# A change to a kernel

A Trainium2 kernel in raw Bass. Each change is traced through the code before it is run; then its result is given, and at the end why.

## The inputs

From the reference program:

~~~python
kernel_name = 'mk_conv_attn_hybrid_d2_conv_nchw128_r2_6cfd5d'
~~~

The reference program's inputs, by name, type and shape:

~~~text
x: float32 [2, 64, 32, 32]
L0_conv_Wq: float32 [64, 64]
L0_conv_bq: float32 [64]
L0_conv_Wk: float32 [64, 64]
L0_conv_bk: float32 [64]
L0_conv_Wv: float32 [64, 64]
L0_conv_bv: float32 [64]
L0_conv_Wo: float32 [64, 64]
L0_conv_bo: float32 [64]
L0_conv_gn_w: float32 [64]
L0_conv_gn_b: float32 [64]
L1_attn_v_matrix: float32 [4, 8, 1, 64, 64]
L1_attn_q_matrix: float32 [4, 8, 1, 64, 64]
L1_ffn_router_w: float32 [64, 8]
L1_ffn_router_b: float32 [8]
L1_ffn_expert_w: float32 [8, 64, 64]
L1_ffn_expert_b: float32 [8, 64]
~~~

## The kernel

This version passes the check below.

~~~python
from contextlib import ExitStack
import concourse.bass as bass
from concourse import mybir
ALU = mybir.AluOpType
ACT = mybir.ActivationFunctionType
AX_X = mybir.AxisListType.X
F32 = mybir.dt.float32
BF16 = mybir.dt.bfloat16
U32 = mybir.dt.uint32
P = 128
B = 2
C = 64
N = 1024
H = 8
DH = C // H
HG = 4
NG = H // HG
NH = 512
HALVES = N // NH
TT = N // P
QB = 256
QT = QB // P
BLOCKS = [(b, g, qb) for b in range(B) for g in range(NG) for qb in range(N // QB)]
UNITS = TT * len(BLOCKS)
PAIRS = HG // 2
VW = 32
LAYERS = 4
NHEAD = 8
E = 8
SCALE = float(DH) ** -0.5
EPS = 1e-5
PARTS = 3
STORED = PARTS + 2
PART_ROWS = DH * PARTS
ZERO_FROM = 64
MAX_ROW = 96
SCORE_ROWS = MAX_ROW + 3
WARM_COLS = 256
LEAD = 15
PV_LAG = 3
ST_BANKS = (4, 5, 6)
PV_BANK = 7
P_RING = 8
IN_REST = 10
PROJ_BANKS = (1, 3)
CEN_BANKS = (0, 2)
YT_BANKS = (6, 7, 0, 1)
GT_BANKS = (2, 5)
GB_BANKS = (3, 4, 5, 0, 1)
MOE_BANKS = (6, 7)
GB_LAG = 4
MOE = [(c, b, k) for c in range(2) for k in range(E // 2) for b in range(B)]
BY_POOL = [i for i in range(len(MOE)) if i % 3 == 1]
BY_DVE = [i for i in range(len(MOE)) if i not in BY_POOL]
SCALED = 6
def conv_attn_hybrid_kernel(nc, x, wqk, wv, wo, cols, bv_row, vt, q_pairs, router, expw, expb, rb_row, consts, cbf, ones, out):
    with ExitStack() as ctx:
        def sb(name, shape, dt=F32):
            return ctx.enter_context(nc.sbuf_tensor(name, shape, dt))
        def sem(name):
            return ctx.enter_context(nc.semaphore(name))
        parts_dram = nc.dram_tensor("parts_scratch", (B, STORED, P, N), BF16, kind="Internal").ap()
        max_dram = nc.dram_tensor("max_scratch", (len(BLOCKS), 3 * HG * QT, P), BF16, kind="Internal").ap()
        psum = ctx.enter_context(nc.psum_tensor("psum", [P, 8, 512], F32))
        cen2 = psum[:, 2:6, :].rearrange("p a (h n) -> p (a h) n", h=2)
        x_sb = sb("x_sb", [P, N])
        wqk_sb = sb("wqk_sb", [P, B, P])
        wv_sb = sb("wv_sb", [P, P])
        wo_sb = sb("wo_sb", [P, P])
        cols_sb = sb("cols_sb", [P, 4])
        bv_sb = sb("bv_sb", [P, P])
        vt_sb = sb("vt_sb", [P, LAYERS, 2, NHEAD // 2 * C])
        q_pair = sb("q_pair", [P, LAYERS, NHEAD // 2, C])
        rw_sb = sb("rw_sb", [P, B * E])
        expw_sb = sb("expw_sb", [P, E // 2, C])
        expb_sb = sb("expb_sb", [P, P])
        rb_sb = sb("rb_sb", [P, E])
        consts_sb = sb("consts_sb", [P, 6, P])
        eye2_sb = sb("eye2_sb", [P, C])
        ident, centre, neg_avg, avg, diag_mask, ident_n = (consts_sb[:, i, :] for i in range(6))
        weight_sb = sb("weight_sb", [P, E])
        cbf_sb = sb("cbf_sb", [P, 1 + B * E // 2, P], BF16)
        ident_bf = cbf_sb[:, 0, :]
        select = cbf_sb[:, 1:, :]
        part = [sb(f"part{i}", [P, B, N], BF16) for i in range(3)]
        rest = sb("rest", [P, B, N])
        warm = sb("warm", [P, 2])
        qop = sb("qop", [P, B, H, N], BF16)
        kop = sb("kop", [P, B, H, N], BF16)
        v_aug = sb("v_aug", [P, TT, B, H, VW])
        negmax = sb("negmax", [P, 2, HG * QT])
        max_rest = sb("max_rest", [P, 2, HG * QT])
        max_part = sb("max_part", [P, 2, 3, HG * QT], BF16)
        max_row = sb("max_row", [3 * HG * QT, 2, P], BF16)
        probs = sb("probs", [P, P_RING, HG, QB])
        o_sb = sb("o_sb", [P, 2, QB])
        rden = sb("rden", [P, 2, QT, HG])
        attn = sb("attn", [P, TT, B, C])
        spare_q = qop[:].rearrange("p b h n -> p (b h n)").bitcast(F32)
        y = spare_q[:, 0:2 * N].rearrange("p (t b u c) -> p t b u c", t=TT, b=B, u=2)
        yt2 = spare_q[:, 2 * N:4 * N].rearrange("p (b n) -> p b n", b=B)
        res = spare_q[:, 4 * N:5 * N]
        scaled = spare_q[:, 5 * N:5 * N + SCALED * NH].rearrange("p (i n) -> p i n", n=NH)
        spare = probs[:].rearrange("p u j n -> p (u j n)").rearrange("p (a n) -> p a n", n=N)
        aff, t1, z_t, t2 = (spare[:, i, :] for i in range(4))
        gate_copy = spare[:, 4, :].rearrange("p (i n) -> p i n", n=NH)
        z, sq = (spare[:, i, :].rearrange("p (t c) -> p t c", c=P) for i in (6, 7))
        attn_t = sb("attn_t", [P, N])
        bn = sb("bn", [P, 2, 6])
        mv = sb("mv", [P, 2])
        neg_mean, mean_b, diff, dev, grstd, gain, shift = (sb(n, [P, 1]) for n in ("neg_mean", "mean_b", "diff", "dev", "grstd", "gain", "shift"))
        ssq = sb("ssq", [P, TT * B])
        rstd = sb("rstd", [P, TT * B])
        var_eps = sb("var_eps", [P, TT * B])
        root = sb("root", [P, TT * B])
        newton = sb("newton", [P, TT * B])
        gram = sb("gram", [P, P])
        gv = sb("gv", [P, B, NHEAD // 2, C])
        w_l = sb("w_l", [P, P])
        u_l = sb("u_l", [P, P])
        tt_l = sb("tt_l", [P, P])
        tt_f = sb("tt_f", [P, P])
        cen_rw = sb("cen_rw", [P, P + B * E])
        lg = sb("lg", [P, TT * B, E])
        lg2 = sb("lg2", [P, TT * B, E])
        m1 = sb("m1", [P, TT * B])
        m2 = sb("m2", [P, TT * B])
        cand = sb("cand", [P, TT * B, E])
        pick = sb("pick", [P, TT * B])
        hot1 = sb("hot1", [P, TT * B, E])
        hot2 = sb("hot2", [P, TT * B, E])
        dlt = sb("dlt", [P, TT * B])
        ed = sb("ed", [P, TT * B])
        gate1 = sb("gate1", [P, TT * B])
        gate2 = sb("gate2", [P, TT * B])
        gates = sb("gates", [P, TT * B, E])
        gate_rest = sb("gate_rest", [P, TT * B, E])
        gate_part = sb("gate_part", [P, TT, P], BF16)
        gate_t = sb("gate_t", [P, N], BF16)
        expb_part = sb("expb_part", [P, 3, P], BF16)
        expb_rest = sb("expb_rest", [P, P])
        names = (
            "warm in_x in_qk in_c in_v in_ident in_rest zeroed_q zeroed_q1 zeroed_k zeroed_v v_ready qk_full part_h part_r part_m part_l v_full "
            "slot_full slot_free st_full exp_done pv_done o_copied out_written pool_chain max_split max_out "
            "dve_chain proj_full crw_full crw_ready mean_ready mean_full dev_ready var_full "
            "aff_ready affine_done t1_ready cen1_full sq1_ready z_ready gram0_full zt_full zt_ready gv_full gv_act gv_dve "
            "m_full w_ready u_full u_ready tt_full tt_ready gram_full gram_ready attn2_full t2_ready cen2_full sq2_ready "
            "y_ready yt_full yt_ready logits_read delta_ready exp2_ready gates_ready gate_zeroed gate_split gt_full "
            "gt_ready var_ready root_ready rstd_ready gt_ready2 gb_full gb_copied scaled_dve scaled_pool moe_done out_done expb_split").split()
        S = {n: sem(n) for n in names}
        ops_ready = [[sem(f"ops_ready{b}{g}") for g in range(NG)] for b in range(B)]
        mrow_in = [sem(f"mrow_in{i}") for i in range(2)]
        N_OPS = 2 * PARTS
        parts_out = [sem(f"parts_out{b}") for b in range(B)]
        jobs_at = {}
        EARLY = TT * (len(BLOCKS) - 2) + PV_LAG + 3
        for u in range(-LEAD, UNITS + 8):
            v = u + LEAD
            jobs = []
            if 0 <= v < UNITS:
                blk, k = divmod(v, TT)
                jobs.append(("max", blk, k // QT, k % QT))
            if v >= TT + 2 and (v - 2) % TT == 0 and (v - 2) // TT <= len(BLOCKS):
                jobs.append(("max_t", (v - 2) // TT - 1, 0, 0))
            w = u - PV_LAG - 1
            if w >= TT and w % TT == 0 and w // TT <= len(BLOCKS):
                jobs.append(("out_t", w // TT - 1, 0, 0))
            if u == EARLY:
                jobs.append(("attn_t", 0, 0, 0))
            if u == UNITS + PV_LAG + 2:
                jobs.append(("attn_t", 1, 0, 0))
            jobs_at[u] = jobs
        SLOT_JOBS = [j for u in range(-LEAD, UNITS + 8) for j in jobs_at[u]]
        def jobs_until(kind, blk):
            return max(r for r, job in enumerate(SLOT_JOBS) if job[:2] == (kind, blk)) + 1
        block = ctx.enter_context(nc.Block())
        @block.sync
        def _(sp):
            sp.dma_start(x_sb[:], x).then_inc(S["in_x"], 16)
            sp.dma_start(cols_sb[:], cols).then_inc(S["in_qk"], 16)
            sp.dma_start(wqk_sb[:], wqk).then_inc(S["in_qk"], 16)
            sp.dma_start(wv_sb[:], wv).then_inc(S["in_v"], 16)
            sp.dma_start(bv_sb[:], bv_row).then_inc(S["in_v"], 16)
            sp.dma_start(cbf_sb[:], cbf.rearrange("p (a n) -> p a n", n=P)).then_inc(S["in_c"], 16)
            sp.dma_start(kop[MAX_ROW:SCORE_ROWS, :, :, :], ones).then_inc(S["in_c"], 16)
            sp.wait_ge(S["zeroed_q"], 1)
            sp.wait_ge(S["zeroed_k"], 1)
            def store_parts(b):
                for i, name in enumerate(("part_h", "part_m", "part_l")):
                    sp.wait_ge(S[name], HALVES * (b + 1))
                    for stored in range(i, STORED, PARTS):
                        sp.dma_start(parts_dram[b, stored, :, :], part[i][:, b, :]).then_inc(parts_out[b], 16)
            def operands(b, g):
                sp.wait_ge(parts_out[b], 16 * STORED)
                sp.wait_ge(S["zeroed_k"], b + 1)
                sp.wait_ge(S["zeroed_q1" if b else "zeroed_q"], 1)
                rows = parts_dram[b].rearrange("s (d w h) n -> (s d) w (h n)", d=DH, w=2)
                at_g = slice(g * HG * N, (g + 1) * HG * N)
                for r in range(PARTS):
                    to = slice(r * PART_ROWS, (r + 1) * PART_ROWS)
                    sp.dma_start(qop[to, b, g * HG:(g + 1) * HG, :],
                                 rows[0:PART_ROWS, 0, at_g]).then_inc(ops_ready[b][g], 16)
                    sp.dma_start(kop[to, b, g * HG:(g + 1) * HG, :],
                                 rows[r * DH:r * DH + PART_ROWS, 1, at_g]).then_inc(ops_ready[b][g], 16)
            def max_rows(i):
                b, g, qb = BLOCKS[i]
                sp.wait_ge(S["slot_free"], jobs_until("max_t", i))
                sp.dma_start(max_dram[i], max_row[:, i % 2, :]).then_inc(S["max_out"], 16)
                sp.wait_ge(S["max_out"], 16 * (i + 1))
                sp.dma_start(qop[MAX_ROW:SCORE_ROWS, b, g * HG:(g + 1) * HG, qb * QB:(qb + 1) * QB],
                             max_dram[i].rearrange("(s j t) n -> s j (t n)", s=PARTS, j=HG)).then_inc(mrow_in[i % 2], 16)
            store_parts(0)
            operands(0, 0)
            max_rows(0)
            operands(0, 1)
            max_rows(1)
            sp.dma_start(consts_sb[:], consts[:, 0:6 * P].rearrange("p (a n) -> p a n", n=P)).then_inc(S["in_ident"], 16)
            store_parts(1)
            max_rows(2)
            operands(1, 0)
            max_rows(3)
            operands(1, 1)
            max_rows(4)
            for at, source in ((weight_sb[:], consts[:, 6 * P:6 * P + E]), (cen_rw[:, 0:P], consts[:, P:2 * P]),
                               (rw_sb[:], router), (wo_sb[:], wo), (expw_sb[:], expw), (expb_sb[:], expb),
                               (rb_sb[:], rb_row),
                               (eye2_sb[:], consts[:, 6 * P + E:])):
                sp.dma_start(at, source).then_inc(S["in_rest"], 16)
            max_rows(5)
            sp.dma_start(vt_sb[:], vt).then_inc(S["in_rest"], 16)
            sp.dma_start(q_pair[:], q_pairs).then_inc(S["in_rest"], 16)
            for i in range(6, len(BLOCKS)):
                max_rows(i)
            for c in range(2):
                sp.wait_ge(S["out_done"], c + 1)
                sp.dma_start(out[:, c * NH:(c + 1) * NH], res[:, c * NH:(c + 1) * NH]).then_inc(S["out_written"], 16)
            sp.wait_ge(S["out_written"], 32)
        @block.tensor
        def _(pe):
            pe.wait_ge(S["in_x"], 16)
            pe.wait_ge(S["in_qk"], 32)
            for i in range(B * HALVES):
                b, hf = divmod(i, HALVES)
                nc.tensor.matmul(psum[:, 4 + i, :], wqk_sb[:, b, :], x_sb[:, hf * NH:(hf + 1) * NH],
                                 start=True, stop=True).then_inc(S["qk_full"], 1)
            pe.wait_ge(S["in_v"], 32)
            for t in range(TT):
                last = nc.tensor.matmul(psum[:, 2 + t // 4, (t % 4) * P:(t % 4 + 1) * P], x_sb[:, t * P:(t + 1) * P],
                                        wv_sb[:], start=True, stop=True, skip_group_check=True)
            last.then_inc(S["v_full"], 1)
            slot = [0]
            def fill_slot(job):
                kind, blk, j, t = job
                r = slot[0]
                slot[0] += 1
                if r >= 2:
                    pe.wait_ge(S["slot_free"], r - 1)
                b, g, qb = BLOCKS[blk]
                if kind == "max":
                    if j == 0 and t == 0:
                        pe.wait_ge(ops_ready[b][g], 16 * N_OPS)
                    if r == 1:
                        pe.wait_ge(S["v_ready"], 1)
                    q = qop[0:MAX_ROW, b, g * HG + j, qb * QB + t * P:qb * QB + (t + 1) * P]
                    for c in range(2):
                        last = nc.tensor.matmul(psum[:, 2 * (r % 2) + c, :], q,
                                                kop[0:MAX_ROW, b, g * HG + j, c * NH:(c + 1) * NH], start=True, stop=True)
                elif kind == "max_t":
                    pe.wait_ge(S["max_split"], blk + 1)
                    pe.wait_ge(S["in_c"], 32)
                    dst = psum[0:3 * HG * QT, 2 * (r % 2), 0:P // 2].bitcast(BF16)
                    last = nc.tensor.transpose(dst, max_part[:, blk % 2, :, :], ident_bf)
                elif kind == "attn_t":
                    pe.wait_ge(S["slot_free"], r)
                    for q in range(TT // 2):
                        last = nc.tensor.transpose(psum[:, 2 * (r % 2), q * P:(q + 1) * P],
                                                   attn[:, blk * TT // 2 + q, :, :], ident)
                else:
                    pe.wait_ge(S["o_copied"], blk + 1)
                    pe.wait_ge(S["in_ident"], 16)
                    for q in range(QT):
                        last = nc.tensor.transpose(psum[:, 2 * (r % 2), q * P:(q + 1) * P],
                                                   o_sb[:, blk % 2, q * P:(q + 1) * P], ident)
                last.then_inc(S["slot_full"], 1)
            def scores(u, pair):
                blk, mt = divmod(u, TT)
                b, g, qb = BLOCKS[blk]
                s = PAIRS * u + pair
                if mt == 0 and pair == 0:
                    pe.wait_ge(mrow_in[blk % 2], 16 * (blk // 2 + 1))
                if s >= len(ST_BANKS):
                    pe.wait_ge(S["exp_done"], s - len(ST_BANKS) + 1)
                elif s == 0:
                    pe.wait_ge(S["in_c"], 32)
                    pe.wait_ge(S["part_r"], B * HALVES)
                for i in range(2):
                    h = g * HG + 2 * pair + i
                    last = nc.tensor.matmul(psum[:, ST_BANKS[s % len(ST_BANKS)], i * QB:(i + 1) * QB],
                                            kop[0:SCORE_ROWS, b, h, mt * P:(mt + 1) * P],
                                            qop[0:SCORE_ROWS, b, h, qb * QB:(qb + 1) * QB],
                                            start=True, stop=True, skip_group_check=True)
                last.then_inc(S["st_full"], 1)
            def values(u):
                blk, mt = divmod(u, TT)
                b, g, qb = BLOCKS[blk]
                pe.wait_ge(S["exp_done"], PAIRS * (u + 1))
                if mt == 0 and blk:
                    pe.wait_ge(S["o_copied"], blk)
                if u == 0:
                    pe.wait_ge(S["v_ready"], 1)
                for j in range(HG):
                    last = nc.tensor.matmul(psum[j * VW:(j + 1) * VW, PV_BANK, 0:QB], v_aug[:, mt, b, g * HG + j, :],
                                            probs[:, u % P_RING, j, :], start=mt == 0, stop=mt == TT - 1,
                                            skip_group_check=True)
                last.then_inc(S["pv_done"], 1)
            def keep_warm(n, bank):
                for _ in range(n):
                    nc.tensor.matmul(psum[:, bank, 0:WARM_COLS], ident_bf, cbf_sb[:, 1:1 + WARM_COLS // P, :],
                                     start=True, stop=True, skip_group_check=True)
            def project(c):
                pe.wait_ge(S["slot_free"], jobs_until("attn_t", c))
                if c == 0:
                    pe.wait_ge(S["in_rest"], 16 * IN_REST)
                nc.tensor.matmul(psum[:, PROJ_BANKS[c], :], wo_sb[:], attn_t[:, c * NH:(c + 1) * NH],
                                 start=True, stop=True).then_inc(S["proj_full"], 1)
            for u in range(-LEAD, UNITS + 8):
                jobs = list(jobs_at[u])
                if u == EARLY + 2:
                    project(0)
                late = len(jobs_at.get(u - 1, ())) > 1
                if 0 <= u < UNITS:
                    scores(u, 0)
                if jobs and not late:
                    fill_slot(jobs.pop(0))
                if 0 <= u < UNITS:
                    scores(u, 1)
                if jobs and not late:
                    fill_slot(jobs.pop(0))
                if 0 <= u - PV_LAG < UNITS:
                    values(u - PV_LAG)
                while jobs:
                    fill_slot(jobs.pop(0))
            keep_warm(6, PV_BANK)
            project(1)
            nc.tensor.matmul(psum[:, 6, 0:B * E], centre, rw_sb[:], start=True, stop=True).then_inc(S["crw_full"], 1)
            keep_warm(10, PV_BANK)
            pe.wait_ge(S["mean_ready"], 1)
            nc.tensor.matmul(psum[:, 4, 0:1], neg_avg, mean_b[:], start=True, stop=True).then_inc(S["mean_full"], 1)
            keep_warm(7, PV_BANK)
            pe.wait_ge(S["dev_ready"], 1)
            nc.tensor.matmul(psum[:, 5, 0:1], avg, dev[:], start=True, stop=True).then_inc(S["var_full"], 1)
            keep_warm(22, PV_BANK)
            for c in range(2):
                pe.wait_ge(S["t1_ready"], c + 1)
                for t in range(4 * c, 4 * c + 4):
                    last = nc.tensor.matmul(psum[:, CEN_BANKS[c], (t % 4) * P:(t % 4 + 1) * P], t1[:, t * P:(t + 1) * P], centre,
                                            start=True, stop=True, skip_group_check=True)
                last.then_inc(S["cen1_full"], 1)
            keep_warm(22, PV_BANK)
            for c in range(2):
                pe.wait_ge(S["z_ready"], c + 1)
                for t in range(4 * c, 4 * c + 4):
                    last = nc.tensor.matmul(psum[:, 6, 0:P], z[:, t, :], z[:, t, :], start=t == 0, stop=t == TT - 1)
            last.then_inc(S["gram0_full"], 1)
            for c in range(2):
                for t in range(4 * c, 4 * c + 4):
                    last = nc.tensor.transpose(psum[:, PROJ_BANKS[c], (t % 4) * P:(t % 4 + 1) * P], z[:, t, :], ident)
                last.then_inc(S["zt_full"], 1)
            for l in range(LAYERS):
                pe.wait_ge(S["gram_ready"], l + 1)
                if l:
                    pe.wait_ge(S["tt_ready"], l)
                for b in range(B):
                    for odd in range(2):
                        last = nc.tensor.matmul(psum[odd * C:(odd + 1) * C, (7, 5)[b], 0:NHEAD // 2 * C],
                                                gram[:, b * C:(b + 1) * C], vt_sb[:, l, odd, :],
                                                start=True, stop=True, skip_group_check=True)
                    last.then_inc(S["gv_full"], 1)
                nc.tensor.matmul(psum[:, 4, 0:C], ident_n, eye2_sb[:], start=True, stop=False, skip_group_check=True)
                for b in range(B):
                    pe.wait_ge(S[("gv_act", "gv_dve")[b]], l + 1)
                    for k in range(NHEAD // 2):
                        last = nc.tensor.matmul(psum[b * C:(b + 1) * C, 4, 0:C], q_pair[:, l, k, :], gv[:, b, k, :],
                                                start=False, stop=k == NHEAD // 2 - 1, skip_group_check=True)
                last.then_inc(S["m_full"], 1)
                pe.wait_ge(S["w_ready"], l + 1)
                if l < LAYERS - 1:
                    nc.tensor.matmul(psum[:, 6, 0:P], gram[:], w_l[:], start=True, stop=True).then_inc(S["u_full"], 1)
                    nc.tensor.matmul(psum[:, 7, 0:P], w_l[:], tt_l[:] if l else ident,
                                     start=True, stop=True).then_inc(S["tt_full"], 1)
                    pe.wait_ge(S["u_ready"], l + 1)
                    nc.tensor.matmul(psum[:, 5, 0:P], w_l[:], u_l[:], start=True, stop=True).then_inc(S["gram_full"], 1)
                else:
                    nc.tensor.matmul(psum[:, 7, 0:P], tt_l[:], w_l[:], start=True, stop=True).then_inc(S["tt_full"], 1)
            pe.wait_ge(S["tt_ready"], LAYERS)
            pe.wait_ge(S["zt_ready"], 2)
            for c in range(2):
                nc.tensor.matmul(psum[:, c, :], tt_f[:], z_t[:, c * NH:(c + 1) * NH],
                                 start=True, stop=True).then_inc(S["attn2_full"], 1)
            pe.wait_ge(S["crw_ready"], 1)
            for c in range(2):
                pe.wait_ge(S["t2_ready"], c + 1)
                for t in range(4 * c, 4 * c + 4):
                    last = nc.tensor.matmul(cen2[:, t, 0:P + B * E], t2[:, t * P:(t + 1) * P], cen_rw[:],
                                            start=True, stop=True, skip_group_check=True)
                last.then_inc(S["cen2_full"], 1)
            keep_warm(46, YT_BANKS[3])
            for c in range(2):
                pe.wait_ge(S["y_ready"], c + 1)
                for b in range(B):
                    for t in range(4 * c, 4 * c + 4):
                        last = nc.tensor.transpose(psum[:, YT_BANKS[2 * c + b], (t % 4) * P:(t % 4 + 1) * P],
                                                   y[:, t, b, :, :], ident)
                    last.then_inc(S["yt_full"], 1)
            keep_warm(12, GT_BANKS[1])
            pe.wait_ge(S["logits_read"], 1)
            for c in range(2):
                pe.wait_ge(S["gate_split"], c + 1)
                for t in range(TT // 2):
                    last = nc.tensor.transpose(psum[:, GT_BANKS[c], t * P // 2:(t + 1) * P // 2].bitcast(BF16),
                                               gate_part[:, c * TT // 2 + t, :], ident_bf)
                last.then_inc(S["gt_full"], 1)
            pe.wait_ge(S["gt_ready"], 1)
            pe.wait_ge(S["gt_ready2"], 1)
            pe.wait_ge(S["expb_split"], 1)
            pe.wait_ge(S["yt_ready"], 4)
            for i in range(len(MOE) + GB_LAG):
                if i < len(MOE):
                    c, b, k = MOE[i]
                    r = i - len(GB_BANKS)
                    if r in BY_DVE:
                        pe.wait_ge(S["scaled_dve"], BY_DVE.index(r) + 1)
                    elif r >= 0:
                        pe.wait_ge(S["gb_copied"], BY_POOL.index(r) + 1)
                    nc.tensor.matmul(psum[:, GB_BANKS[i % len(GB_BANKS)], :], select[:, b * (E // 2) + k, :],
                                     gate_t[:, c * NH:(c + 1) * NH], start=True, stop=True).then_inc(S["gb_full"], 1)
                r = i - GB_LAG
                if r >= 0:
                    c, b, k = MOE[r]
                    if b == 0 and k == 0:
                        for s in range(3):
                            nc.tensor.matmul(psum[:, MOE_BANKS[c], :], expb_part[:, s, :],
                                             gate_t[:, c * NH:(c + 1) * NH], start=s == 0, stop=False,
                                             skip_group_check=True)
                    if r in BY_DVE:
                        pe.wait_ge(S["scaled_dve"], BY_DVE.index(r) + 1)
                    else:
                        pe.wait_ge(S["scaled_pool"], BY_POOL.index(r) + 1)
                    nc.tensor.matmul(psum[b * C:(b + 1) * C, MOE_BANKS[c], :], expw_sb[:, k, :],
                                     scaled[:, r % SCALED, :], start=False, stop=k == E // 2 - 1,
                                     skip_group_check=True).then_inc(S["moe_done"], 1)
        @block.gpsimd
        def _(pool):
            def zero(op, b):
                return nc.gpsimd.memset(op[ZERO_FROM:MAX_ROW, b, :, :].bitcast(U32), 0)
            zero(kop, 0).then_inc(S["zeroed_k"], 1)
            pool.wait_ge(S["zeroed_k"], 1)
            nc.gpsimd.memset(v_aug[:], 0.0).then_inc(S["pool_chain"], 1)
            pool.wait_ge(S["pool_chain"], 1)
            nc.gpsimd.memset(v_aug[:, :, :, :, DH:DH + 1], 1.0).then_inc(S["zeroed_v"], 1)
            pool.wait_ge(S["zeroed_v"], 1)
            zero(kop, 1).then_inc(S["zeroed_k"], 1)
            pool.wait_ge(S["zeroed_k"], 2)
            zero(qop, 1).then_inc(S["zeroed_q1"], 1)
            pool.wait_ge(S["zeroed_q1"], 1)
            chain = [1]
            def link(ins):
                chain[0] += 1
                ins.then_inc(S["pool_chain"], 1)
                pool.wait_ge(S["pool_chain"], chain[0])
            split_done = {}
            def split(first, parts, rest_, last_inc):
                link(nc.gpsimd.tensor_copy(parts[0], first))
                link(nc.gpsimd.tensor_tensor(rest_, first, parts[0], ALU.subtract))
                link(nc.gpsimd.tensor_copy(parts[1], rest_))
                nc.gpsimd.tensor_tensor(parts[2], rest_, parts[1], ALU.subtract).then_inc(S[last_inc], 1)
                split_done[last_inc] = split_done.get(last_inc, 0) + 1
                pool.wait_ge(S[last_inc], split_done[last_inc])
            for blk in range(len(BLOCKS)):
                pool.wait_ge(S["slot_free"], jobs_until("max", blk))
                if blk >= 2:
                    pool.wait_ge(S["slot_free"], jobs_until("max_t", blk - 2))
                i = blk % 2
                split(negmax[:, i, :], [max_part[:, i, s, :] for s in range(3)], max_rest[:, i, :], "max_split")
                if blk == 0:
                    nc.gpsimd.memset(gate_part[:].bitcast(U32), 0).then_inc(S["gate_zeroed"], 1)
                    pool.wait_ge(S["gate_zeroed"], 1)
                if blk == 10:
                    pool.wait_ge(S["in_rest"], 16 * IN_REST)
                    split(expb_sb[:], [expb_part[:, s, :] for s in range(3)], expb_rest[:], "expb_split")
            for n, i in enumerate(BY_POOL):
                c, b, k = MOE[i]
                pool.wait_ge(S["gb_copied"], n + 1)
                if i >= SCALED:
                    pool.wait_ge(S["moe_done"], i - SCALED + 1)
                if n == 0:
                    pool.wait_ge(S["yt_ready"], 4)
                nc.gpsimd.tensor_tensor(scaled[:, i % SCALED, :], gate_copy[:, n % 2, :],
                                        yt2[:, b, c * NH:(c + 1) * NH], ALU.mult).then_inc(S["scaled_pool"], 1)
                pool.wait_ge(S["scaled_pool"], n + 1)
        @block.scalar
        def _(act):
            act.wait_ge(S["warm"], 1)
            nc.scalar.activation(warm[:, 1:2], warm[:, 0:1], ACT.Exp).then_inc(S["warm"], 1)
            act.wait_ge(S["in_qk"], 32)
            for b in range(B):
                for hf in range(HALVES):
                    act.wait_ge(S["qk_full"], HALVES * b + hf + 1)
                    nc.scalar.activation(part[0][:, b, hf * NH:(hf + 1) * NH], psum[:, 4 + HALVES * b + hf, :],
                                         ACT.Identity, bias=cols_sb[:, 0:1]).then_inc(S["part_h"], 1)
                for hf in range(HALVES):
                    act.wait_ge(S["part_r"], HALVES * b + hf + 1)
                    nc.scalar.activation(part[1][:, b, hf * NH:(hf + 1) * NH], rest[:, b, hf * NH:(hf + 1) * NH],
                                         ACT.Copy).then_inc(S["part_m"], 1)
            for u in range(UNITS + PV_LAG + 1):
                if u < UNITS:
                    if u >= P_RING:
                        act.wait_ge(S["pv_done"], u - P_RING + 1)
                    for pair in range(PAIRS):
                        s = PAIRS * u + pair
                        act.wait_ge(S["st_full"], s + 1)
                        nc.scalar.activation(probs[:, u % P_RING, 2 * pair:2 * pair + 2, :],
                                             psum[:, ST_BANKS[s % len(ST_BANKS)], :].rearrange("p (i n) -> p i n", i=2),
                                             ACT.Exp, scale=SCALE).then_inc(S["exp_done"], 1)
                w = u - PV_LAG - (TT - 1)
                if w >= 0 and w % TT == 0:
                    blk = w // TT
                    act.wait_ge(S["pv_done"], TT * (blk + 1))
                    if blk >= 2:
                        act.wait_ge(S["slot_free"], jobs_until("out_t", blk - 2))
                    nc.scalar.activation(o_sb[:, blk % 2, :], psum[:, PV_BANK, 0:QB], ACT.Copy).then_inc(S["o_copied"], 1)
            nc.scalar.activation(warm[:, 1:2], warm[:, 0:1], ACT.Sqrt).then_inc(S["warm"], 1)
            act.wait_ge(S["crw_full"], 1)
            nc.scalar.activation(cen_rw[:, P:], psum[:, 6, 0:B * E], ACT.Copy).then_inc(S["crw_ready"], 1)
            def roots(i, n):
                act.wait_ge(S["var_ready"], i + 1)
                nc.scalar.activation(root[:, 0:n], var_eps[:, 0:n], ACT.Sqrt).then_inc(S["root_ready"], 1)
            roots(0, 1)
            act.wait_ge(S["aff_ready"], 1)
            for c in range(2):
                nc.scalar.activation(aff[:, c * NH:(c + 1) * NH], psum[:, PROJ_BANKS[c], :], ACT.Identity,
                                     bias=shift[:], scale=gain[:]).then_inc(S["affine_done"], 1)
            for c in range(2):
                act.wait_ge(S["cen1_full"], c + 1)
                nc.scalar.activation(sq[:, 4 * c:4 * c + 4, :], psum[:, CEN_BANKS[c], :].rearrange("p (t c) -> p t c", t=4),
                                     ACT.Square).then_inc(S["sq1_ready"], 1)
            roots(1, TT * B)
            for c in range(2):
                act.wait_ge(S["zt_full"], c + 1)
                nc.scalar.activation(z_t[:, c * NH:(c + 1) * NH], psum[:, PROJ_BANKS[c], :], ACT.Copy).then_inc(S["zt_ready"], 1)
            for l in range(LAYERS):
                act.wait_ge(S["gv_full"], 2 * l + 1)
                nc.scalar.activation(gv[:, 0, :, :],
                                     psum[:, 7, 0:NHEAD * C // 2].rearrange("p (j c) -> p j c", c=C),
                                     ACT.Copy).then_inc(S["gv_act"], 1)
                act.wait_ge(S["tt_full"], l + 1)
                nc.scalar.activation(tt_l[:] if l < LAYERS - 1 else tt_f[:], psum[:, 7, 0:P],
                                     ACT.Copy).then_inc(S["tt_ready"], 1)
            for c in range(2):
                act.wait_ge(S["cen2_full"], c + 1)
                nc.scalar.activation(sq[:, 4 * c:4 * c + 4, :], cen2[:, 4 * c:4 * c + 4, 0:P],
                                     ACT.Square).then_inc(S["sq2_ready"], 1)
            roots(2, TT * B)
            def normalise(c):
                act.wait_ge(S["logits_read"], 1)
                for t in range(4 * c, 4 * c + 4):
                    for b in range(B):
                        last = nc.scalar.activation(y[:, t, b, :, :],
                                                    cen2[:, t:t + 1, b * C:(b + 1) * C].broadcast_to([P, 2, C]), ACT.Copy,
                                                    scale=rstd[:, t * B + b:t * B + b + 1])
                last.then_inc(S["y_ready"], 1)
            normalise(0)
            act.wait_ge(S["delta_ready"], 1)
            nc.scalar.activation(ed[:], dlt[:], ACT.Exp).then_inc(S["exp2_ready"], 1)
            normalise(1)
            for i in range(4):
                c, b = divmod(i, 2)
                act.wait_ge(S["yt_full"], i + 1)
                nc.scalar.activation(yt2[:, b, c * NH:(c + 1) * NH], psum[:, YT_BANKS[i], :],
                                     ACT.Copy).then_inc(S["yt_ready"], 1)
            act.wait_ge(S["gt_full"], 1)
            nc.scalar.activation(gate_t[:, 0:NH], psum[:, GT_BANKS[0], 0:NH // 2].bitcast(BF16),
                                 ACT.Copy).then_inc(S["gt_ready"], 1)
            for n, i in enumerate(BY_POOL):
                act.wait_ge(S["gb_full"], i + 1)
                if n >= 2:
                    act.wait_ge(S["scaled_pool"], n - 1)
                nc.scalar.activation(gate_copy[:, n % 2, :], psum[:, GB_BANKS[i % len(GB_BANKS)], :],
                                     ACT.Copy).then_inc(S["gb_copied"], 1)
        @block.vector
        def _(dve):
            V = nc.vector
            chain = [0]
            def link(ins):
                chain[0] += 1
                ins.then_inc(S["dve_chain"], 1)
                dve.wait_ge(S["dve_chain"], chain[0])
            V.memset(warm[:], 0.0).then_inc(S["warm"], 1)
            V.memset(qop[ZERO_FROM:MAX_ROW, 0, :, :].bitcast(U32), 0).then_inc(S["zeroed_q"], 1)
            for b in range(B):
                for hf in range(HALVES):
                    at = slice(hf * NH, (hf + 1) * NH)
                    dve.wait_ge(S["part_h"], HALVES * b + hf + 1)
                    V.scalar_tensor_tensor(out=rest[:, b, at], in0=psum[:, 4 + HALVES * b + hf, :],
                                           scalar=cols_sb[:, 0:1], in1=part[0][:, b, at], op0=ALU.add,
                                           op1=ALU.subtract).then_inc(S["part_r"], 1)
                for hf in range(HALVES):
                    at = slice(hf * NH, (hf + 1) * NH)
                    dve.wait_ge(S["part_m"], HALVES * b + hf + 1)
                    V.tensor_tensor(part[2][:, b, at], rest[:, b, at], part[1][:, b, at],
                                    ALU.subtract).then_inc(S["part_l"], 1)
            dve.wait_ge(S["v_full"], 1)
            dve.wait_ge(S["zeroed_v"], 1)
            dve.wait_ge(S["in_v"], 32)
            for t in range(TT):
                last = V.tensor_tensor(v_aug[:, t, :, :, 0:DH].rearrange("p b h d -> p (b h) d"),
                                       psum[:, 2 + t // 4, (t % 4) * P:(t % 4 + 1) * P].rearrange("p (h d) -> p h d", d=DH),
                                       bv_sb[:].rearrange("p (h d) -> p h d", d=DH), ALU.add)
            last.then_inc(S["v_ready"], 1)
            for r, (kind, blk, j, t) in enumerate(SLOT_JOBS):
                bank = 2 * (r % 2)
                b, g, qb = BLOCKS[blk]
                i = blk % 2
                dve.wait_ge(S["slot_full"], r + 1)
                if kind == "max":
                    if j == 0 and t == 0 and blk >= 2:
                        dve.wait_ge(S["max_split"], blk - 1)
                    V.tensor_reduce(negmax[:, i, j * QT + t:j * QT + t + 1],
                                    psum[:, bank:bank + 2, :].rearrange("p a n -> p (a n)"), AX_X, ALU.max,
                                    negate=True).then_inc(S["slot_free"], 1)
                elif kind == "max_t":
                    if blk >= 2:
                        dve.wait_ge(mrow_in[i], 16 * (blk // 2))
                    V.tensor_copy(max_row[:, i, :], psum[0:3 * HG * QT, bank, 0:P // 2].bitcast(BF16)
                                  ).then_inc(S["slot_free"], 1)
                elif kind == "attn_t":
                    V.tensor_copy(attn_t[:, blk * NH:(blk + 1) * NH], psum[:, bank, :]).then_inc(S["slot_free"], 1)
                    dve.wait_ge(S["proj_full"], blk + 1)
                    link(V.bn_stats(bn[:, blk, :], psum[:, PROJ_BANKS[blk], :]))
                else:
                    o = psum[:, bank, 0:QT * P].rearrange("p (t j v) -> p t j v", t=QT, j=HG)
                    link(V.reciprocal(rden[:, i, :, :], o[:, :, :, DH]))
                    dst = attn[:, qb * QT:(qb + 1) * QT, b, g * HG * DH:(g + 1) * HG * DH]
                    V.tensor_tensor(dst.rearrange("p t (j d) -> p t j d", j=HG), o[:, :, :, 0:DH],
                                    rden[:, i, :, :].rearrange("p t (j o) -> p t j o", o=1).broadcast_to([P, QT, HG, DH]),
                                    ALU.mult).then_inc(S["slot_free"], 1)
            link(V.bn_aggr(mv[:], bn[:].rearrange("p a b -> p (a b)")))
            V.tensor_tensor(mean_b[:], mv[:, 0:1], cols_sb[:, 1:2], ALU.add).then_inc(S["mean_ready"], 1)
            dve.wait_ge(S["mean_full"], 1)
            dve.wait_ge(S["mean_ready"], 1)
            link(V.tensor_tensor(diff[:], psum[:, 4, 0:1], mean_b[:], ALU.add))
            V.scalar_tensor_tensor(out=dev[:], in0=diff[:], scalar=diff[:], in1=mv[:, 1:2], op0=ALU.mult,
                                   op1=ALU.add).then_inc(S["dev_ready"], 1)
            link(V.tensor_tensor(neg_mean[:], psum[:, 4, 0:1], cols_sb[:, 1:2], ALU.add))
            def reciprocal_root(i, variance, scale, out, n):
                v, y0, w = var_eps[:, 0:n], root[:, 0:n], newton[:, 0:n]
                V.tensor_scalar(v, variance, scale, EPS, ALU.mult, ALU.add).then_inc(S["var_ready"], 1)
                dve.wait_ge(S["var_ready"], i + 1)
                dve.wait_ge(S["root_ready"], i + 1)
                link(V.reciprocal(y0, y0))
                link(V.tensor_tensor(w, y0, y0, ALU.mult))
                link(V.scalar_tensor_tensor(out=w, in0=w, scalar=-0.5, in1=v, op0=ALU.mult, op1=ALU.mult))
                return V.scalar_tensor_tensor(out=out, in0=w, scalar=1.5, in1=y0, op0=ALU.add, op1=ALU.mult)
            dve.wait_ge(S["var_full"], 1)
            link(reciprocal_root(0, psum[:, 5, 0:1], 1.0, grstd[:], 1))
            link(V.tensor_tensor(gain[:], grstd[:], cols_sb[:, 2:3], ALU.mult))
            V.scalar_tensor_tensor(out=shift[:], in0=neg_mean[:], scalar=gain[:], in1=cols_sb[:, 3:4], op0=ALU.mult,
                                   op1=ALU.add).then_inc(S["aff_ready"], 1)
            for c in range(2):
                dve.wait_ge(S["affine_done"], c + 1)
                V.tensor_tensor(t1[:, c * NH:(c + 1) * NH], aff[:, c * NH:(c + 1) * NH], x_sb[:, c * NH:(c + 1) * NH],
                                ALU.add).then_inc(S["t1_ready"], 1)
            def token_rstd(norm):
                for c in range(2):
                    dve.wait_ge(S[f"sq{norm}_ready"], c + 1)
                    last = V.tensor_reduce(ssq[:, 8 * c:8 * c + 8],
                                           sq[:, 4 * c:4 * c + 4, :].rearrange("p t (b c) -> p (t b) c", b=B), AX_X,
                                           ALU.add)
                link(last)
                return reciprocal_root(norm, ssq[:], 1.0 / C, rstd[:], TT * B)
            link(token_rstd(1))
            for c in range(2):
                V.tensor_tensor(z[:, 4 * c:4 * c + 4, :].rearrange("p t (b c) -> p t b c", b=B),
                                psum[:, CEN_BANKS[c], :].rearrange("p (t b c) -> p t b c", b=B, c=C),
                                rstd[:, 8 * c:8 * c + 8].rearrange("p (t b o) -> p t b o", b=B, o=1)
                                .broadcast_to([P, 4, B, C]), ALU.mult).then_inc(S["z_ready"], 1)
            dve.wait_ge(S["gram0_full"], 1)
            V.tensor_tensor(gram[:], psum[:, 6, 0:P], diag_mask, ALU.mult).then_inc(S["gram_ready"], 1)
            for l in range(LAYERS):
                dve.wait_ge(S["gv_full"], 2 * l + 2)
                V.tensor_copy(gv[:, 1, :, :],
                              psum[:, 5, 0:NHEAD * C // 2].rearrange("p (j c) -> p j c", c=C)).then_inc(S["gv_dve"], 1)
                dve.wait_ge(S["m_full"], l + 1)
                V.scalar_tensor_tensor(out=w_l[:].rearrange("p (b c) -> p b c", b=B),
                                       in0=psum[:, 4:5, 0:C].broadcast_to([P, B, C]), scalar=1.0 / (N * NHEAD),
                                       in1=diag_mask.rearrange("p (b c) -> p b c", b=B),
                                       op0=ALU.mult, op1=ALU.mult).then_inc(S["w_ready"], 1)
                if l < LAYERS - 1:
                    dve.wait_ge(S["u_full"], l + 1)
                    V.tensor_copy(u_l[:], psum[:, 6, 0:P]).then_inc(S["u_ready"], 1)
                    dve.wait_ge(S["gram_full"], l + 1)
                    V.tensor_copy(gram[:], psum[:, 5, 0:P]).then_inc(S["gram_ready"], 1)
            for c in range(2):
                dve.wait_ge(S["attn2_full"], c + 1)
                V.tensor_tensor(t2[:, c * NH:(c + 1) * NH], psum[:, c, :], t1[:, c * NH:(c + 1) * NH],
                                ALU.add).then_inc(S["t2_ready"], 1)
            token_rstd(2).then_inc(S["rstd_ready"], 1)
            dve.wait_ge(S["rstd_ready"], 1)
            G8 = TT * B // 2
            def halves(step):
                for c in range(2):
                    dve.wait_ge(S["dve_chain"], chain[0] - 1)
                    chain[0] += 1
                    step(c).then_inc(S["dve_chain"], 1)
            def of(v, c):
                return v[:, c * G8:(c + 1) * G8]
            def over_e(v, c):
                return of(v, c).rearrange("p (a o) -> p a o", o=1).broadcast_to([P, G8, E])
            def over_tokens(v):
                return v[:].rearrange("p (o e) -> p o e", o=1).broadcast_to([P, G8, E])
            dve.wait_ge(S["in_rest"], 16 * IN_REST)
            link(V.tensor_tensor(lg[:].rearrange("p (t b) e -> p t b e", b=B),
                                 cen2[:, :, P:P + B * E].rearrange("p t (b e) -> p t b e", b=B),
                                 rstd[:].rearrange("p (t b o) -> p t b o", b=B, o=1).broadcast_to([P, TT, B, E]),
                                 ALU.mult))
            V.memset(warm[:, 0:1], 0.0).then_inc(S["logits_read"], 1)
            halves(lambda c: V.tensor_tensor(of(lg, c), of(lg, c), over_tokens(rb_sb), ALU.add))
            def one_hot_of_largest(logits, largest, hot):
                halves(lambda c: V.tensor_reduce(of(largest, c), of(logits, c), AX_X, ALU.max))
                halves(lambda c: V.tensor_tensor(of(cand, c), of(logits, c), over_e(largest, c), ALU.is_equal))
                halves(lambda c: V.tensor_tensor(of(cand, c), of(cand, c), over_tokens(weight_sb), ALU.mult))
                halves(lambda c: V.tensor_reduce(of(pick, c), of(cand, c), AX_X, ALU.max))
                halves(lambda c: V.tensor_tensor(of(hot, c), over_tokens(weight_sb), over_e(pick, c), ALU.is_equal))
            one_hot_of_largest(lg, m1, hot1)
            halves(lambda c: V.scalar_tensor_tensor(out=of(lg2, c), in0=of(hot1, c), scalar=-3e38, in1=of(lg, c),
                                                    op0=ALU.mult, op1=ALU.add))
            one_hot_of_largest(lg2, m2, hot2)
            V.tensor_tensor(dlt[:], m2[:], m1[:], ALU.subtract).then_inc(S["delta_ready"], 1)
            dve.wait_ge(S["exp2_ready"], 1)
            link(V.tensor_scalar(gate1[:], ed[:], 1.0, None, ALU.add))
            halves(lambda c: V.tensor_tensor(of(hot2, c), of(hot2, c), over_e(ed, c), ALU.mult))
            link(V.reciprocal(gate1[:], gate1[:]))
            halves(lambda c: V.tensor_tensor(of(gates, c), of(hot1, c), of(hot2, c), ALU.add))
            halves(lambda c: V.tensor_tensor(of(gates, c), of(gates, c), over_e(gate1, c), ALU.mult))
            dve.wait_ge(S["gate_zeroed"], 1)
            def by_tile(v, c):
                return of(v, c).rearrange("p (t b) e -> p t (b e)", b=B)
            def gp(s, c):
                return gate_part[:, c * TT // 2:(c + 1) * TT // 2, s * B * E:(s + 1) * B * E]
            halves(lambda c: V.tensor_copy(gp(0, c), by_tile(gates, c)))
            halves(lambda c: V.tensor_tensor(by_tile(gate_rest, c), by_tile(gates, c), gp(0, c), ALU.subtract))
            halves(lambda c: V.tensor_copy(gp(1, c), by_tile(gate_rest, c)))
            for c in range(2):
                dve.wait_ge(S["dve_chain"], chain[0] - 1 + c)
                V.tensor_tensor(gp(2, c), by_tile(gate_rest, c), gp(1, c), ALU.subtract).then_inc(S["gate_split"], 1)
            dve.wait_ge(S["gt_full"], 2)
            V.tensor_copy(gate_t[:, NH:], psum[:, GT_BANKS[1], 0:NH // 2].bitcast(BF16)).then_inc(S["gt_ready2"], 1)
            for n, i in enumerate(BY_DVE):
                c, b, k = MOE[i]
                dve.wait_ge(S["gb_full"], i + 1)
                if i >= SCALED:
                    dve.wait_ge(S["moe_done"], i - SCALED + 1)
                V.tensor_tensor(scaled[:, i % SCALED, :], psum[:, GB_BANKS[i % len(GB_BANKS)], :],
                                yt2[:, b, c * NH:(c + 1) * NH], ALU.mult).then_inc(S["scaled_dve"], 1)
                if i == BY_DVE[-3]:
                    dve.wait_ge(S["moe_done"], len(MOE) // 2)
                    V.tensor_tensor(res[:, 0:NH], psum[:, MOE_BANKS[0], :], t2[:, 0:NH], ALU.add).then_inc(S["out_done"], 1)
            dve.wait_ge(S["moe_done"], len(MOE))
            V.tensor_tensor(res[:, NH:], psum[:, MOE_BANKS[1], :], t2[:, NH:], ALU.add).then_inc(S["out_done"], 1)
def kernel(**inputs):
    import numpy as np
    import concourse.bacc as bacc
    from concourse.bass_utils import run_bass_kernel_spmd
    f32 = np.float32
    get = {k.removeprefix("L0_conv_").removeprefix("L1_"): np.asarray(v, f32) for k, v in inputs.items()}
    def diag(a, n=B):
        out = np.zeros((n * a.shape[0], n * a.shape[1]), a.dtype)
        for i in range(n):
            out[i * a.shape[0]:(i + 1) * a.shape[0], i * a.shape[1]:(i + 1) * a.shape[1]] = a
        return out
    x = get["x"].reshape(P, N)
    def by_channel(q, k):
        return np.stack([q, k]).reshape(2, H, DH, -1).transpose(2, 0, 1, 3).reshape(P, -1)
    qk = by_channel(get["Wq"], get["Wk"]).T
    wqk = np.zeros((P, B, P), f32)
    for b in range(B):
        wqk[b * C:(b + 1) * C, b] = qk
    cols = np.stack([by_channel(get["bq"], get["bk"])[:, 0]] + [np.tile(get[n], B) for n in ("bo", "gn_w", "gn_b")], 1)
    bv_row = np.broadcast_to(np.tile(get["bv"], B), (P, P))
    v, q = get["attn_v_matrix"][:, :, 0], get["attn_q_matrix"][:, :, 0]
    by_parity = v.reshape(LAYERS, NHEAD // 2, 2, C, C)
    vt = np.tile(by_parity.transpose(4, 0, 2, 1, 3).reshape(C, LAYERS, 2, NHEAD // 2 * C), (B, 1, 1, 1))
    q_pairs = q.reshape(LAYERS, NHEAD // 2, 2, C, C).transpose(2, 4, 0, 1, 3).reshape(P, LAYERS, NHEAD // 2, C)
    cen_r = diag(get["ffn_router_w"])
    expw = get["ffn_expert_w"].reshape(E // 2, 2 * C, C).transpose(1, 0, 2)
    expb = np.zeros((P, P), f32)
    expb[:3 * B * E] = np.tile(diag(get["ffn_expert_b"]), (3, 1))
    rb_row = np.broadcast_to(get["ffn_router_b"], (P, E))
    eye = np.eye(P, dtype=f32)
    group = C // 8
    avg = np.kron(np.eye(P // group), np.full((group, group), 1.0 / group)).astype(f32)
    centre = eye - diag(np.full((C, C), 1.0 / C, f32))
    consts = np.concatenate([eye, centre, -avg, avg, diag(np.ones((C, C), f32)), eye * (N * NHEAD),
                             np.broadcast_to(np.arange(E, 0, -1, dtype=f32), (P, E)), np.tile(np.eye(C, dtype=f32), (B, 1))], 1)
    select = np.zeros((P, B * E // 2, P), f32)
    for s in range(3):
        for b in range(B):
            for e in range(E):
                select[(s * B + b) * E + e, b * (E // 2) + e // 2, (e % 2) * C:(e % 2 + 1) * C] = 1
    import ml_dtypes
    bf = ml_dtypes.bfloat16
    cbf = np.concatenate([eye.astype(bf), select.reshape(P, -1).astype(bf)], 1)
    ones = np.ones((3, B, H, N), bf)
    nc = bacc.Bacc("TRN2", target_bir_lowering=False, num_devices=1)
    arrays, args = {}, []
    for name, a in dict(x=x, wqk=wqk, wv=diag(get["Wv"].T.copy()), wo=diag(get["Wo"].T.copy()), cols=cols, bv_row=bv_row, vt=vt,
                        q_pairs=q_pairs, router=cen_r, expw=expw, expb=expb, rb_row=rb_row, consts=consts, cbf=cbf,
                        ones=ones).items():
        a = np.ascontiguousarray(a)
        arrays[f"in_{name}"] = a
        args.append(nc.dram_tensor(f"in_{name}", a.shape, mybir.dt.from_np(a.dtype), kind="ExternalInput").ap())
    args.append(nc.dram_tensor("out", (P, N), F32, kind="ExternalOutput").ap())
    conv_attn_hybrid_kernel(nc, *args)
    r = run_bass_kernel_spmd(nc, [arrays], core_ids=[0])
    return r.results[0]["out"].reshape(B, C, 32, 32)
~~~

## The check

Each version is built for the chip and then run in the instruction-level simulator with its race detector on. The run must end, and the outputs must be finite and agree with the reference within bounds. A version can fail by a data race, a semaphore race, a deadlock, NaN or inf, wrong values, a read of memory that it has not written, or a refusal by the build. The simulator fills memory that was never written with NaN and refuses most reads of bytes that still belong to an earlier tile. The race detector takes semaphore waits and drains, with what follows from them, as order. Queue order serves between TensorE's matmuls and transposes, except in the row-tile case below; on another engine it does not order a compute instruction's write after an earlier compute instruction's read, whatever the distance. It also counts as data races, when nothing orders them, two engines on one PSUM bank and 32-partition quadrant, reads included; two matmuls from different row tiles of one tiling mode into one bank and quadrant; and two Pool instructions in which different Q7 cores both read or both write the same 16 partitions, the cores being counted from each operand's start partition. A wait on an engine's compute instruction covers its earlier compute instructions. Most reads of SBUF or PSUM bytes last written under another tensor's name are refused, padding included.

## Change 1, to the kernel above

~~~diff
--- before.py
+++ after.py
@@ -404,15 +404,14 @@
                     last = nc.tensor.matmul(cen2[:, t, 0:P + B * E], t2[:, t * P:(t + 1) * P], cen_rw[:],
                                             start=True, stop=True, skip_group_check=True)
                 last.then_inc(S["cen2_full"], 1)
-            keep_warm(46, YT_BANKS[3])
-            for c in range(2):
-                pe.wait_ge(S["y_ready"], c + 1)
+            keep_warm(44, YT_BANKS[3])
+            for c in range(2):
+                pe.wait_ge(S["y_ready"], TT * B // 2 * (c + 1))
                 for b in range(B):
                     for t in range(4 * c, 4 * c + 4):
                         last = nc.tensor.transpose(psum[:, YT_BANKS[2 * c + b], (t % 4) * P:(t % 4 + 1) * P],
                                                    y[:, t, b, :, :], ident)
                     last.then_inc(S["yt_full"], 1)
-            keep_warm(12, GT_BANKS[1])
             pe.wait_ge(S["logits_read"], 1)
             for c in range(2):
                 pe.wait_ge(S["gate_split"], c + 1)
@@ -561,18 +560,16 @@
                 nc.scalar.activation(sq[:, 4 * c:4 * c + 4, :], cen2[:, 4 * c:4 * c + 4, 0:P],
                                      ACT.Square).then_inc(S["sq2_ready"], 1)
             roots(2, TT * B)
-            def normalise(c):
-                act.wait_ge(S["logits_read"], 1)
-                for t in range(4 * c, 4 * c + 4):
-                    for b in range(B):
-                        last = nc.scalar.activation(y[:, t, b, :, :],
-                                                    cen2[:, t:t + 1, b * C:(b + 1) * C].broadcast_to([P, 2, C]), ACT.Copy,
-                                                    scale=rstd[:, t * B + b:t * B + b + 1])
-                last.then_inc(S["y_ready"], 1)
-            normalise(0)
-            act.wait_ge(S["delta_ready"], 1)
-            nc.scalar.activation(ed[:], dlt[:], ACT.Exp).then_inc(S["exp2_ready"], 1)
-            normalise(1)
+            nc.scalar.activation(warm[:, 1:2], warm[:, 0:1], ACT.Exp).then_inc(S["warm"], 1)
+            act.wait_ge(S["logits_read"], 1)
+            for t in range(TT):
+                if t == TT - 2:
+                    act.wait_ge(S["delta_ready"], 1)
+                    nc.scalar.activation(ed[:], dlt[:], ACT.Exp).then_inc(S["exp2_ready"], 1)
+                for b in range(B):
+                    nc.scalar.activation(y[:, t, b, :, :],
+                                         cen2[:, t:t + 1, b * C:(b + 1) * C].broadcast_to([P, 2, C]), ACT.Copy,
+                                         scale=rstd[:, t * B + b:t * B + b + 1]).then_inc(S["y_ready"], 1)
             for i in range(4):
                 c, b = divmod(i, 2)
                 act.wait_ge(S["yt_full"], i + 1)
@@ -719,11 +716,11 @@
             def over_tokens(v):
                 return v[:].rearrange("p (o e) -> p o e", o=1).broadcast_to([P, G8, E])
             dve.wait_ge(S["in_rest"], 16 * IN_REST)
-            link(V.tensor_tensor(lg[:].rearrange("p (t b) e -> p t b e", b=B),
-                                 cen2[:, :, P:P + B * E].rearrange("p t (b e) -> p t b e", b=B),
-                                 rstd[:].rearrange("p (t b o) -> p t b o", b=B, o=1).broadcast_to([P, TT, B, E]),
-                                 ALU.mult))
-            V.memset(warm[:, 0:1], 0.0).then_inc(S["logits_read"], 1)
+            V.tensor_tensor(lg[:].rearrange("p (t b) e -> p t b e", b=B),
+                            cen2[:, :, P:P + B * E].rearrange("p t (b e) -> p t b e", b=B),
+                            rstd[:].rearrange("p (t b o) -> p t b o", b=B, o=1).broadcast_to([P, TT, B, E]),
+                            ALU.mult).then_inc(S["logits_read"], 1)
+            dve.wait_ge(S["logits_read"], 1)
             halves(lambda c: V.tensor_tensor(of(lg, c), of(lg, c), over_tokens(rb_sb), ALU.add))
             def one_hot_of_largest(logits, largest, hot):
                 halves(lambda c: V.tensor_reduce(of(largest, c), of(logits, c), AX_X, ALU.max))
~~~

### Trace

1. Diff inventory, in order.
   - PE: `keep_warm(46, YT_BANKS[3])` becomes 44, into bank 1.
   - PE: the wait on `y_ready` goes from `c + 1` to `TT * B // 2 * (c + 1)`.
   - PE: `keep_warm(12, GT_BANKS[1])` into bank 5 is removed.
   - ACT: a new `Exp` from `warm[:, 0:1]` to `warm[:, 1:2]`, incrementing `warm`.
   - ACT: `normalise(0)`, exp of `dlt`, `normalise(1)` becomes one loop over t. The exp sits at t == TT - 2, and every copy increments `y_ready`.
   - DVE: the `lg` multiply increments `logits_read` directly. Its `link` goes, the memset of `warm[:, 0:1]` goes, and a DVE wait on `logits_read` is added.

2. Warm-up in bank 1. Bank 1 was last read by DVE in `t2 = psum[:, c, :] + t1`, which increments `t2_ready`. PE passes `t2_ready` 2 before the second group of cen2 matmuls, and `keep_warm` follows those. The next user is the transpose for c=1, b=1, also PE and also `start` fresh by nature. 44 against 46 changes only time. The warm matmul reads `ident_bf` and `cbf_sb`, loaded long before. Closed.

3. `y_ready` counts. TT=8 and B=2, so the waits are 8 and 16.
   - ACT trips: t=0 gives values 1, 2; t=3 gives 7, 8; t=5 gives 11, 12; t=7 gives 15, 16.
   - PE for c=0 reads `y[:, 0..3, b]`, exactly the first eight writes; for c=1 it reads t=4..7, the last eight.
   - Could value 8 be met by another mix of increments? Only ACT increments it, and the Trainium skill's PSUM page describes the ScalarE queue as strict FIFO. The eighth increment therefore belongs to t=3, b=1. No other engine waits on or clears this semaphore.

4. Does PE's c=0 transpose meet ACT, which still reads cen2? The transposes write `YT_BANKS[0]`=6 and `YT_BANKS[1]`=7. ACT at t=4..7 reads cen2 rows in banks 4 and 5. These banks differ. For c=1 the targets are 0 and 1, whose last foreign readers were the `t2` adds. Banks 6 and 7 were read by the `u_l` copy and the `tt_f` copy, which PE has waited for through `u_ready` and `tt_ready` LAYERS. Closed.

5. Removed warm-up in bank 5. It carried no wait and no increment. The next PE instructions wait on `logits_read` 1 and `gate_split` 1, 2, then transpose into bank 2 and bank 5. Readers of these banks are ACT's 16 copies, covered with its earlier `sq2` reads by `y_ready` 16, and DVE's `lg` multiply, covered by `logits_read`. Nothing relied on the removed matmuls' data, since the transposes overwrite and the copy reads only the transposed half of the bank.

6. The new `warm` activation. `warm[:, 0:1]` was written by DVE's first memset; ACT's opening `act.wait_ge(S["warm"], 1)` orders it.
   - Writes of `warm[:, 1:2]` are now three: Exp, Sqrt, Exp. Is the third ordered after the Sqrt? ACT increments `crw_ready` after the Sqrt. PE waits on `crw_ready` before the cen2 matmuls, and ACT waits on `cen2_full`. A wait on an ACT instruction covers its earlier ones, so the order holds.
   - The DVE memset that would have written `warm[:, 0:1]` near this read is gone, so no new write conflicts with the read.
   - Semaphore `warm`: the only wait is for 1, placed before ACT's own first increment, so it can be met only by DVE's. A third ACT increment changes nothing.
   - The value is exp(0)=1. Table placement: the Trainium skill's ScalarE page says the back end puts a load before every activation that needs one. Closed.

7. `logits_read` moved onto the multiply. ACT waits for it, then reads `cen2` and `rstd`.
   - `rstd` was written by `token_rstd(2)` with `rstd_ready`, and DVE waited on that before `lg`. ACT's wait thus covers `rstd`.
   - Bank use: DVE reads banks 2 to 5 in `lg`; ACT touches them only after that multiply completes. ACT's earlier `sq2` reads are covered by DVE's wait on `sq2_ready` 1 and 2. The new Exp is SBUF only, so it may overlap `lg` freely.

8. DVE chain arithmetic. Let K be `chain[0]` after the last `link` inside `reciprocal_root(2, ...)`; that link already waited for K.
   - The first `halves` now waits K-1 for c=0, then K for c=1, both already met, leaving K+2. Its input `lg` needs the multiply, which `dve.wait_ge(S["logits_read"], 1)` covers, so the missing link costs no edge.
   - The next `halves`, the max over `lg`, waits K+1 for c=0 and K+2 for c=1: each its own half's add. All later uses are relative to `chain[0]`, including `chain[0] - 1 + c` before `gate_split`, so the shift by one is uniform.

9. Could the exp at t=6 block? ACT has completed 12 copies and waits for `delta_ready`. DVE reaches `dlt` through its own chain with no wait on `y_ready`, then waits for `exp2_ready`, which ACT gives next. PE needs 8 for c=0, already available, and 16 after ACT resumes. PE's gate transposes follow, and DVE's wait on `gt_full` 2 follows its own `gate_split` increments. No cycle.
   - `ed` is read by DVE only after `exp2_ready`; `dlt` is complete at `delta_ready`. The 16 `y` destinations are disjoint, both dims of `[P, 2, C]` matching the broadcast source as before.

10. Downstream. ACT copies to `yt2` after `yt_full` 1..4; four increments still come from PE, one per (c, b). `yt2` occupies 2N:4N of `spare_q`, and `y` 0:2N, so they do not meet. The later gb matmuls enter banks 3, 4, 5, 0, 1 after `gt_ready2` and `yt_ready` 4, which cover the remaining readers.

11. Weighing. No fault was found on any path. The riskiest new access is DVE's in-place add on `lg` without the old chain link, closed by `dve.wait_ge(S["logits_read"], 1)`. Second is PE's partial read of `y`, closed by the counts 8 and 16 on an in-order engine. The forecast is that the version passes.

Verdict before the run: it passes the check (chance of passing: 95 in 100).

### Result

The version passed the check.

## Why change 1 passed

A near version failed with a data race:

~~~text
RaceCondition: Single-core race (core 0)
WRITE(warm) without proper synchronization with prior op READ(warm) which is Activation instruction #303, but this WRITE is only synchronized with Activation instructions through #302.
Prior Instruction I-3489 : ACT Activation out=[dt.float32@warm_set+1:[[2, 128], [1, 1]]] in=[dt.float32@warm_set:[[2, 128], [1, 1]], 0, 1, 0] func=ActivationFunctionType.Exp  update:S[warm]++1
Current Instruction I-4053 : DVE Memset wait:S[dve_chain]>=36 out=[dt.float32@warm_set:[[2, 128], [1, 1]]] mode=Const constant=0  update:S[logits_read]++1
~~~

From that version to this one:

~~~diff
--- before.py
+++ after.py
@@ -717,9 +717,9 @@
                 return v[:].rearrange("p (o e) -> p o e", o=1).broadcast_to([P, G8, E])
             dve.wait_ge(S["in_rest"], 16 * IN_REST)
-            link(V.tensor_tensor(lg[:].rearrange("p (t b) e -> p t b e", b=B),
-                                 cen2[:, :, P:P + B * E].rearrange("p t (b e) -> p t b e", b=B),
-                                 rstd[:].rearrange("p (t b o) -> p t b o", b=B, o=1).broadcast_to([P, TT, B, E]),
-                                 ALU.mult))
-            V.memset(warm[:, 0:1], 0.0).then_inc(S["logits_read"], 1)
+            V.tensor_tensor(lg[:].rearrange("p (t b) e -> p t b e", b=B),
+                            cen2[:, :, P:P + B * E].rearrange("p t (b e) -> p t b e", b=B),
+                            rstd[:].rearrange("p (t b o) -> p t b o", b=B, o=1).broadcast_to([P, TT, B, E]),
+                            ALU.mult).then_inc(S["logits_read"], 1)
+            dve.wait_ge(S["logits_read"], 1)
             halves(lambda c: V.tensor_tensor(of(lg, c), of(lg, c), over_tokens(rb_sb), ALU.add))
             def one_hot_of_largest(logits, largest, hot):
~~~

The place most exposed is `warm[:, 0:1]`. After `roots(2, TT * B)`, ACT issues the new `Exp` that reads this column. DVE waits for root 3 through `root_ready`. That wait covers ACT up to the root's `Sqrt`, but not the `Exp` behind it.

The near version kept `V.memset(warm[:, 0:1], 0.0).then_inc(S["logits_read"], 1)`. Its message names READ(warm) by Activation #303, I-3489, and a DVE Memset, I-4053, synchronised only through #302 (likely that root). The memset waited only on `dve_chain`. Nothing made DVE wait for the `Exp`: its increment goes to `warm`, which DVE never waits on.

The passing version has no such memset. The `lg` multiply itself carries `logits_read`, so no later write of column 0 remains. The line `dve.wait_ge(S["logits_read"], 1)` replaces the lost `link` and orders the in-place add on `lg` after the multiply.

In the kernel before the change the same memset was safe. ACT's last reader of the column was the `Sqrt` before `crw_ready`, which PE, the cen2 matmuls and the `root_ready` wait put before it.

The deciding rule, from the check's text and the message, is that a write needs a semaphore path from the earlier read on another engine; a wait covers only instructions up to the one that increments.

On a chip. No chip run of this version is shown, and a pass in the simulator leaves that open.

The trace in hindsight. The forecast was right. Step 6 decided it: it noted that the DVE memset "is gone, so no new write conflicts with the read". Step 11 nevertheless ranked the `lg` add as riskiest; the run of the near version points to `warm`.

Step 5, "Readers of these banks are ACT's 16 copies": only 8 of the 16 read banks 2 and 5 (t = 0, 1, 6, 7). The wait for 16 still covers them.

Step 6, "Writes of `warm[:, 1:2]` are now three": four, since `V.memset(warm[:], 0.0)` also writes it; the first `warm` wait orders it.

The pass settles the doubts on `y_ready` 8 and 16, the chain arithmetic and the `dlt` wait, in the simulator only.

To carry over. When an instruction that reads a scratch column is added on one engine, check every later write of that column on other engines, and whether their waits reach that new instruction or only the one before it.
